# A change to a kernel

A Trainium2 kernel in raw Bass. Each change is traced through the code before it is run; then its result is given, and at the end why.

## The inputs

The reference program's inputs, by name, type and shape:

~~~text
x: float32 [6250, 128]
src: int32 [100000]
dst: int32 [100000]
edge_attr_64: float32 [100000, 64]
edge_weight: float32 [100000]
L1_gnn_ln_g: float32 [128]
L1_gnn_ln_b: float32 [128]
L1_gnn_W_l: float32 [128, 128]
L1_gnn_b_l: float32 [128]
L1_gnn_W_r: float32 [128, 128]
L1_gnn_b_r: float32 [128]
L1_gnn_att: float32 [8, 16]
L1_gnn_bias: float32 [128]
L2_gnn_W1: float32 [320, 128]
L2_gnn_b1: float32 [128]
L2_gnn_W2: float32 [128, 128]
L2_gnn_b2: float32 [128]
L2_gnn_Wn: float32 [128, 128]
L2_gnn_bn: float32 [128]
L2_gnn_gamma: float32 [128]
L2_gnn_beta: float32 [128]
L3_gnn_w_self: float32 [128, 128]
L3_gnn_b_self: float32 [128]
L3_gnn_w_neigh: float32 [128, 128]
L3_gnn_b_neigh: float32 [128]
L3_gnn_w_id: float32 [128, 128]
L3_gnn_b_id: float32 [128]
L3_gnn_a_low: float32 [128, 1]
L3_gnn_ab_low: float32 [1]
L3_gnn_a_high: float32 [128, 1]
L3_gnn_ab_high: float32 [1]
L3_gnn_a_id: float32 [128, 1]
L3_gnn_ab_id: float32 [1]
~~~

## The kernel

This version passes the check below. Parts that the changes do not touch are left out, as marked.

~~~python
from contextlib import ExitStack
import concourse.bass as bass
from concourse import mybir
F32 = mybir.dt.float32
I32 = mybir.dt.int32
U32 = mybir.dt.uint32
U8 = mybir.dt.uint8
BF16 = mybir.dt.bfloat16
ALU = mybir.AluOpType
ACT = mybir.ActivationFunctionType
AX_X = mybir.AxisListType.X
NODES, EDGES, D, REL, HEADS = 6250, 100000, 128, 64, 8
P = 128
HC = D // HEADS
TQ = 4
NIT = 14
QB = 14
NQ = NIT * QB
NT = NQ * TQ
EPAD = NT * P
CH = 7
TP = NT // CH
NB = -(-NODES // P)
NPAD = NB * P
BT = 7
NBAT = NB // BT
QE = TQ * P
UNDER_WAY = 42
WRING = 7
RING = 2 * WRING
FILLS = WRING
# ... lines 32 to 34 left out
ROWW = D + 2 * HEADS
# ... lines 36 to 41 left out
EPS = 1e-5
LRANK, SLOT, WEIGHT, FIRST = range(4)
# ... lines 44 to 47 left out
ONEHOT_LEAD = 5
GATHER_QUADS = 4
PE_QUADS, DVE_QUADS, SP_QUADS = 4, 7, 4
# ... lines 51 to 54 left out
def gnn_program(nc, x, src_e, dst_t, prev_t, next_t, dst_e, last_row, weight_e, rel_t,
# ... lines 56 to 59 left out
    with ExitStack() as ctx:
        def sb(name, shape, dt=F32):
            return ctx.enter_context(nc.sbuf_tensor(name, shape, dt))
        def sem(name):
            return ctx.enter_context(nc.semaphore(name))
# ... lines 65 to 82 left out
        rec = sb("rec", [P, NT, 4])
# ... lines 84 to 92 left out
        w_lr, w_ab = sb("w_lr", [P, 2 * D]), sb("w_ab", [P, 2 * D])
        biases, bias_parts = sb("biases", [3, 5 * D]), sb("bias_parts", [P, 5 * D], BF16)
        b_lr, b_u, b_n = biases[:, 0:2 * D], biases[:, 2 * D:3 * D], biases[:, 3 * D:5 * D]
        b_lr_parts, b_u_parts, b_n_parts = (bias_parts[:, f:t] for f, t in ((0, 2 * D), (2 * D, 3 * D), (3 * D, 5 * D)))
        ones_b, lnb3 = sb("ones_b", [P, P], BF16), sb("lnb3", [P, 3])
# ... lines 98 to 101 left out
        biasg_b, b2_b, gamma_b, beta_b = (sb(n, [P, D]) for n in ("biasg_b", "b2_b", "gamma_b", "beta_b"))
# ... lines 103 to 118 left out
        onehot = quads[:].rearrange("p r (t e) -> p r t e", e=P)
# ... lines 120 to 131 left out
        msg = sb("msg", [P, 2, TQ, ROWW])
        rdr = msg[:].rearrange("p r t f -> p (r t f)")[:, 0:BT * P]
# ... lines 134 to 143 left out
        y7, x7, h7, ht7 = (nodes[:, k * BT:(k + 1) * BT, :] for k in range(4))
        nt7 = sb("nt7", [P, BT, D])
# ... lines 146 to 153 left out
                3: work[:, NB * D:NB * D + WRING * QE].rearrange("p (r f) -> p r f", f=D)}
        def quad_rows(l, q):
            s = q % RING
            of, s = (g, s) if s < WRING else (more[l], s - WRING)
            return of[:, s * TQ:(s + 1) * TQ, :]
        bst = sb("bst", [P, BT, 6])
        mv = sb("mv", [P, 2, BT, 2])
        var, std, rstd, nshift = (sb(n, [P, 2, BT]) for n in ("var", "std", "rstd", "nshift"))
        nwt2 = sb("nwt2", [P, 2, BT])
        nwt = nwt2[:, 0]
        rden = sb("rden", [P, BT, HEADS])
        z_id, z_mix = sb("z_id", [P, 5, BT]), sb("z_mix", [P, 5, BT * 2])
        hist = sb("hist", [NB, 8, P])
        histi = sb("histi", [NB, 2, P], I32)
        nlr_s = sb("nlr_s", [NB, P], BF16)
# ... lines 169 to 181 left out
        hilo_i = acc[:, 2 * NT:4 * NT].bitcast(I32).rearrange("p (k t) -> p k t", k=2)
        lrank_b = nview(nt7, TP, BF16)[:, 0:CH * P].rearrange("p (c e) -> p c e", e=P)
        tsm = sb("tsm", [TP, 12, CH])
# ... lines 185 to 190 stand in the diff
            if len(bank) == 4:
                both_sums = ctx.enter_context(nc.psum_tensor("bank4_5", [P, 2, 512], F32))
                bank += [both_sums[:, 0, :], both_sums[:, 1, :]]
# ... lines 194 to 200 left out
        tables_in, src_in, x_in, weights_in = (sem(n) for n in ("tables_in", "src_in", "x_in", "weights_in"))
        consts_made, zeros_made, zeroed = sem("consts_made"), sem("zeros_made"), sem("zeroed")
        prep_pe, prep_dve, rows_ready, rows_saved, rank0_in = (
            sem(n) for n in ("prep_pe", "prep_dve", "rows_ready", "rows_saved", "rank0_in"))
        pool_step, offs_ready = sem("pool_step"), sem("offs_ready")
        tables_kept, lrow_in = sem("tables_kept"), sem("lrow_in")
        block_in, nlr_in = ([sem(f"{n}{s}") for s in range(2)] for n in ("block_in", "nlr_in"))
        rdr_in, first_blocks = sem("rdr_in"), sem("first_blocks")
        pair_done, pair_read = sem("pair_done"), sem("pair_read")
        sel_ready, flips_done, rows_copied, sums_done, sums_read = (
            sem(n) for n in ("sel_ready", "flips_done", "rows_copied", "sums_done", "sums_read"))
        gathered = [sem(f"gathered{s}") for s in range(RING)]
        partial_done, partial_copied, banks_cleared = (sem(n) for n in ("partial_done", "partial_copied", "banks_cleared"))
        partial_stored = [sem(f"partial_stored{r}") for r in range(2)]
        onehot_ready, slots_equal, scan_ahead, bias_added = (
            sem(n) for n in ("onehot_ready", "slots_equal", "scan_ahead", "bias_added"))
        hist_ready, hist_done, hist_pe, hist_dve = (sem(n) for n in ("hist_ready", "hist_done", "hist_pe", "hist_dve"))
        loaded = {l: [sem(f"loaded{l}_{s}") for s in range(WRING)] for l in (1, 2)}
        expanded = {l: sem(f"expanded{l}") for l in (1, 2)}
        onehot_t_ready = {l: sem(f"onehot_t_ready{l}") for l in (1, 2)}
        slope_ready, leaky_ready, alpha_done, alpha_copied, scan_done, max_t_done = (
            sem(n) for n in ("slope_ready", "leaky_ready", "alpha_done", "alpha_copied", "scan_done", "max_t_done"))
        ex_ready, weighted = sem("ex_ready"), sem("weighted")
        hidden_ready, hidden_used, messages_ready = (sem(n) for n in ("hidden_ready", "hidden_used", "messages_ready"))
        tails_in, last_tails_in, heads_in, chain_pe, chain_dve, chain_act, chain_out = (
            sem(n) for n in ("tails_in", "last_tails_in", "heads_in", "chain_pe", "chain_dve", "chain_act", "chain_out"))
        node_rows, node_rows_read = [sem(f"node_rows{s}") for s in range(SUMS_RING)], sem("node_rows_read")
        var_ready, std_ready = sem("var_ready"), sem("std_ready")
        norm_ready, xt_done, xt_copied, z_done, node_out = (
            sem(n) for n in ("norm_ready", "xt_done", "xt_copied", "z_done", "node_out"))
        half_done, half_split = sem("half_done"), sem("half_split")
        first_states_kept = sem("first_states_kept")
        rel_cleared = sem("rel_cleared")
        rows_stored, rank_scattered = ([sem(f"{n}{s}") for s in range(2)] for n in ("rows_stored", "rank_scattered"))
        state_kept, state_stored = sem("state_kept"), sem("state_stored")
# ... lines 236 to 241 stand in the diff
        def sweep(stages, beside=None):
            most = max(lead for _, lead in stages)
            for i in range(-most, NQ):
# ... lines 245 to 265 left out
        def states(b):
            if isinstance(b, int):
                return xa[:, b * BT:(b + 1) * BT, :]
            return xa[:, bass.ds(b * BT, BT), :]
        def loaded_values(engine, table, first, count, top):
            _, values = nc.values_load_multi_w_load_instructions(
                table[0:1, first:first + count], engines=[engine], min_val=0, max_val=top,
# ... lines 273 to 291 left out
        def _(sp):
# ... lines 293 to 298 left out
            loads = [
                (w_lr[:, 0:D], W_l), (w_lr[:, D:], W_r), (w_ab[:, 0:D], W1[0:D, :]), (w_ab[:, D:], W1[D:2 * D, :]),
                (b_lr[:, 0:D], bcast(b_l, 3)), (b_lr[:, D:], bcast(b_r, 3)), (lng[:], col(ln_g)), (lnb[:], col(ln_b)),
                (attc[:], col(att.rearrange("h c -> (h c)"))), (b1c[:], col(b1)), (w1c[0:REL, :], W1[2 * D:, :]),
                (w2_s[:], W2), (wn_s[:], Wn), (b_u, bcast(bn, 3)),
                (biasg_b[:], bcast(bias, P)), (b2_b[:], bcast(b2, P)), (gamma_b[:], bcast(gamma, P)), (beta_b[:], bcast(beta, P)),
# ... lines 305 to 328 left out
            sp.dma_start(part_d[0:ZROWS, :].rearrange("(p r) f -> p r f", p=P),
                         zeros[:, 0:ROWW].unsqueeze(1).broadcast_to([P, 7, ROWW])).then_inc(zeroed, 16)
            for to in (xr_d, b_d):
                sp.dma_start(to[0:XROWS, :].rearrange("(p r) f -> p r f", p=P),
                             zeros[:, 0:D].unsqueeze(1).broadcast_to([P, XROWS // P, D])).then_inc(zeroed, 16)
# ... lines 334 to 344 left out
            def load_blocks(at):
                b, layer = at % NBAT, (0, 2, 3)[at // NBAT]
                first = loaded_values(mybir.EngineType.SP, block_rank, b * BT, BT, NPAD)
# ... lines 348 to 351 left out
                for r in range(BT):
                    sp.dma_start(wins[:, at % 2, r, :], acc[:, bass.ds(first[r], P)]).then_inc(block_in[at % 2], 16)
# ... lines 354 to 359 left out
            def load_windows(l, by_rank):
                held, by_rank = [], by_rank.bitcast(U8).rearrange("r e -> (r e)")
                def stage(n, q):
# ... lines 363 to 366 left out
                    for t in range(TQ):
                        first = held[i % SP_QUADS * TQ + t]
# ... lines 369 to 403 left out
        def _(pool):
# ... lines 405 to 430 left out
            def gather_quads(l, table):
                rows_used, before = ((partial_done, FILLS), (weighted, 2), (expanded[2], WRING), (partial_done, FILLS + 3 * NQ))[l]
# ... lines 433 to 435 left out
                for i in range(NQ):
                    if i % GATHER_QUADS == 0 and i + GATHER_QUADS > RING:
                        pool.wait_ge(rows_used, before + i + GATHER_QUADS - RING)
# ... lines 439 to 444 left out
            def chain():
                early = (CH - 1) * TP // TQ
                def rows_in(buf, idx, c, quads_in, done):
                    pool.indirect_dma_start(buf[:, c, :], None, part_d[0:ZROWS + quads_in * QE, :],
                                            bass.IndirectOffsetOnAxis(idx[:, c:c + 1].bitcast(U32), 0)).then_inc(done, 16)
# ... lines 450 to 480 left out
            def select(layer, b):
# ... lines 482 to 484 left out
                if layer == 2:
                    if b == 0:
                        pool.wait_ge(partial_done, FILLS + 3 * NQ)
                    pool.tensor_scalar(sel[:, at % 2].rearrange("p r n -> p (r n)"), nlr[:, at % 2, :], iota_col[:, 0:1],
                                       None, ALU.is_equal).then_inc(sel_ready, 1)
# ... lines 490 to 524 left out
        def _(pe):
            def mm(to, lhsT, rhs, start=True, stop=True):
                return nc.tensor.matmul(to, lhsT, rhs, start=start, stop=stop, skip_group_check=True)
# ... lines 528 to 542 left out
            mm(bank[4][0:TP, CH:2 * CH], ones[0:TP, 0:TP], tsm[:, 0, :]).then_inc(prep_pe, 1)
# ... lines 544 to 549 left out
            last.then_inc(prep_pe, 1)
# ... lines 551 to 561 left out
            def sum_ranks(l, rows_of, rows_ready):
                held = []
                def stage(n, q):
# ... lines 565 to 571 left out
                    if i < len(PARTIAL_BANKS[l]):
                        pe.wait_ge(onehot_ready, at + 1)
# ... lines 574 to 577 left out
                    for t in range(TQ):
                        if t == TQ - 1 and l == 3 and i + 1 < NQ:
                            pe.wait_ge(gathered[(i + 1) % RING], quad_gathered(l, i + 1))
                        last = mm(to[:, bass.ds(off[t], P) if t else slice(0, P)], rows_of(l, q, t), onehot[:, r, t, :], start=t == 0, stop=t == TQ - 1)
# ... lines 582 to 585 left out
            def count(n, q):
                i, r = n * QB + q, q % WRING
                pe.wait_ge(hist_ready, i + 1)
                for t in range(TQ):
                    if t == TQ - 1 and i + 1 >= COUNT_LEAD:
                        pe.wait_ge(gathered[(i + 1 - COUNT_LEAD) % RING], quad_gathered(0, i + 1 - COUNT_LEAD))
                    last = mm(bank[3][0:NB, 0:P], hilo1[:, r, t, HI, 0:NB], hilo1[:, r, t, LO, :], start=False, stop=False)
# ... lines 593 to 598 left out
            def chain_sums():
                w, per = D + HEADS, 3
                for c2 in range(CH):
                    to = bank[c2 // per][0:TP, (c2 % per) * w:(c2 % per + 1) * w]
                    for c in range(c2 + 1):
                        last = mm(to, chain_m[:, c2 * (c2 + 1) // 2 + c, :], tails[:, c, 0:w],
# ... lines 605 to 617 left out
            def select_sums(at, base, bias_row=None):
                pe.wait_ge(rows_copied, at + 1)
                pe.wait_ge(sel_ready, at + 1)
                pe.wait_ge(sums_read, at + 1)
                for r in range(BT):
                    to = bank[base + r // 4][:, (r % 4) * D:(r % 4 + 1) * D]
                    last = mm(to, sel[:, at % 2, r, :], rows[:, at % 2, r, :], stop=bias_row is None)
                    if bias_row is not None:
                        last = mm(to, ones_b[:], bias_row, start=False)
                last.then_inc(sums_done, 1)
            def tables_on_pe(m, q):
                if not is_batch(m, NIT // 2 - 1):
# ... lines 630 to 636 stand in the diff
                if q == STEP_TABLES + 3:
                    pe.wait_ge(hist_dve, 2)
                    flip(bank[2][0:1, P + 2 * NB:P + 3 * NB], htot[:, 1:2])
# ... lines 640 to 643 left out
            sweep([(sum_ranks(0, gathered_rows, None), 0), (count, COUNT_LEAD)], tables_on_pe)
# ... lines 645 to 652 left out
            def project_pairs(b, banks, w, bias):
                for k in range(4):
# ... lines 655 to 663 left out
                    for m, r in enumerate(blocks):
                        at = to[:, m * wide:(m + 1) * wide]
                        last = mm(at, ht7[:, r, :], w[:, f0:f0 + wide], stop=bias is None)
                        if bias is not None:
                            last = mm(at, ones_b[:], bias[:, f0:f0 + wide], start=False)
# ... lines 669 to 674 left out
            for b in range(NBAT):
                pe.wait_ge(norm_ready, b + 1)
                pe.wait_ge(xt_copied, b + 1)
                to_columns(h7, D, 2).then_inc(xt_done, 1)
# ... lines 679 to 683 left out
                project_pairs(b, (6, 7), w_lr, b_lr_parts)
            def expand_gat(n, q):
# ... lines 686 to 690 left out
                for t in range(TQ):
# ... lines 692 to 695 left out
                    last = mm(bank[r][:, t * P:(t + 1) * P], win[:, s * TQ + t, :], onehot_t[:, r, t * P:(t + 1) * P],
                              start=False)
                last.then_inc(expanded[1], 1)
            def scores(n, q):
                i, r = n * QB + q, q % 2
                pe.wait_ge(leaky_ready, i + 3)
                for t in range(TQ):
                    last = mm(bank[(3, 6)[r]][0:TQ * HEADS, 0:P], att_q[:, t, :], hid[:, r, t * P:(t + 1) * P],
                              start=t == 0, stop=t == TQ - 1)
                last.then_inc(alpha_done, 1)
            def maxima_t(n, q):
# ... lines 707 to 710 left out
                mm(bank[2][:, 0:2 * TQ * HEADS], tops[:, r, :], less_top[:]).then_inc(max_t_done, 1)
# ... lines 712 to 723 left out
            for b in range(NBAT, 2 * NBAT):
                pe.wait_ge(norm_ready, b + 1)
                pe.wait_ge(xt_copied, b + 1)
                to_columns(h7, D, 0).then_inc(xt_done, 1)
# ... lines 728 to 761 left out
            def own_projections(b, q):
                if q == STEP_FLIP:
# ... lines 764 to 766 left out
                    to_columns(x7, D, 0).then_inc(xt_done, 1)
# ... lines 768 to 801 left out
        def _(act):
            act.sem_inc(partial_copied, FILLS)
            act.sem_inc(alpha_copied, 2)
            act.sem_inc(ex_ready, 2)
# ... lines 806 to 811 left out
            act.sem_inc(sums_read, 1)
# ... lines 813 to 828 left out
            def clear(l, i):
                nc.scalar.copy(partial_bank(l, i)[:, P:QE].rearrange("p (t e) -> p t e", e=P),
                               zeros[:, 0:P].unsqueeze(1).broadcast_to([P, TQ - 1, P])).then_inc(banks_cleared, 1)
# ... lines 832 to 854 left out
            def root(count, k=0):
                act.wait_ge(var_ready, count + 1)
                nc.scalar.activation(std[:, k], var[:, k], ACT.Sqrt).then_inc(std_ready, 1)
            def columns_out(done, base=0):
                act.wait_ge(xt_done, done + 2)
                act.wait_ge(z_done, done + 1)
                nc.scalar.copy(ht7[:, 0:4, :], bank[base][:, :].rearrange("p (r n) -> p r n", n=P))
                return nc.scalar.copy(ht7[:, 4:BT, :], bank[base + 1][:, 0:3 * P].rearrange("p (r n) -> p r n", n=P))
# ... lines 863 to 885 left out
            def copy_rows(at):
                act.wait_ge(flips_done, at + 1)
                if at >= 2:
                    act.wait_ge(sums_done, at)
                nc.scalar.copy(rows[:, at % 2, 0:4, :], bank[0][:, :].rearrange("p (r f) -> p r f", f=D))
                nc.scalar.copy(rows[:, at % 2, 4:BT, :],
                               bank[1][:, 0:3 * D].rearrange("p (r f) -> p r f", f=D)).then_inc(rows_copied, 1)
            def apply_norm(of, to, k, count, done, free=None):
                act.wait_ge(scale_ready, count + 1)
                if free is not None:
                    act.wait_ge(free[0], free[1])
                for r in range(BT):
                    last = nc.scalar.activation(to[:, r, :], of[:, r, :], ACT.Identity, bias=nshift[:, k, r:r + 1],
                                                scale=rstd[:, k, r:r + 1])
                last.then_inc(done, 1)
            act.wait_ge(prep_dve, 3)
            clear_first(0)
            sweep([(clear_again(0), 0)])
            act.wait_ge(hist_dve, 3)
            act.wait_ge(zeroed, 16 * 3)
            def first_std(b):
                act.wait_ge(var_ready, b + 1)
                nc.scalar.activation(std[:], var[:], ACT.Sqrt).then_inc(std_ready, 1)
            def first_norm(b):
                apply_norm((y7, x7)[b % 2], h7, 1, b, norm_ready, (xt_done, b + 1))
            nc.scalar.activation(std[:, 0], ones[:, 0:BT], ACT.Sqrt)
            copy_rows(0)
            copy_rows(1)
            first_std(0)
            first_norm(0)
            copy_rows(2)
            for b in range(NBAT):
# ... lines 918 to 925 left out
                if b + 3 < NBAT:
                    copy_rows(b + 3)
# ... lines 928 to 933 left out
                i, r = n * QB + q, q % 2
                act.wait_ge(alpha_done, i + 3)
                nc.scalar.copy(alpha_t[:, r, :], bank[(3, 6)[r]][0:TQ * HEADS, 0:P]).then_inc(alpha_copied, 1)
# ... lines 937 to 944 stand in the diff
            nc.scalar.activation(cexp[:, 0], cexp[:, 0], ACT.Exp)
            nc.scalar.activation(cexp[:, 1], cexp[:, 1], ACT.Exp)
            nc.scalar.activation(cexp[:, 2], cexp[:, 2], ACT.Exp).then_inc(chain_act, 1)
            root(NBAT)
            columns_out(NBAT).then_inc(xt_copied, 1)
            for b in range(NBAT, 2 * NBAT):
                rows_out(b, (2, 3, 4, 5), a_d)
                if b + 1 < 2 * NBAT:
                    root(b + 1)
# ... lines 954 to 959 left out
            clear_first(2)
            sweep([(load_columns(2), WRING + 1), (hidden, 2), (clear_again(2), 0)])
# ... lines 962 to 968 stand in the diff
                              x7[:]).then_inc(state_stored, 16)
                nc.scalar.copy(states(b), x7[:]).then_inc(state_kept, 1)
            copy_rows(NBAT)
# ... lines 972 to 988 stand in the diff
                if k == 0:
                    nc.scalar.activation(z[:, 2, :], z[:, 1, :], ACT.Sqrt).then_inc(exp_ready, 1)
                else:
                    nc.scalar.activation(z[:, 2, :], z[:, 1, :], ACT.Exp, scale=(1.0, -1.0)[k - 1]).then_inc(exp_ready, 1)
            def split(b, k, c):
                z = bank[OWN_BANKS[k % 2]][:, 0:c * 2 * D].rearrange("p (r f) -> p r f", f=2 * D)
                nc.scalar.copy(own[:, bass.ds(b * BT + 2 * k, c), :], z[:, :, 0:D])
                return nc.scalar.activation(y7[:, 2 * k:2 * k + c, :], z[:, :, D:], ACT.Relu)
            def own_columns(b, q):
# ... lines 998 to 1005 left out
                if q == STEP_SPLIT2:
# ... lines 1007 to 1010 left out
                    nc.scalar.activation(h7[:], y7[:], ACT.Square).then_inc(split_ready, 1)
# ... lines 1012 to 1038 left out
            def results(b):
                apply_norm(y7, x7, 0, 3 * NBAT + b, out_ready, (out_stored, 16 + 16 * b))
                act.wait_ge(out_ready, b + 1)
                act.dma_start(out[b * BT * P:(b + 1) * BT * P, :].rearrange("(j k) f -> k j f", k=P),
                              x7[:]).then_inc(out_stored, 16)
            def mix_step(b):
# ... lines 1045 to 1047 left out
                first = is_batch(b, 0)
                if not first:
                    root(4 * NBAT + b - 1)
                squares(b)
                gates(b)
                if not first:
# ... lines 1054 to 1060 left out
        def _(dve):
# ... lines 1062 to 1097 left out
            dve.wait_ge(prep_pe, 1)
# ... lines 1099 to 1107 left out
            v.tensor_tensor(slotf, lrank, tsm[:, 4, :].unsqueeze(2).broadcast_to([TP, CH, P]), ALU.add)
# ... lines 1109 to 1129 left out
            dve.wait_ge(prep_pe, 2)
            for field, k in ((SLOT, 0), (FIRST, 2), (LRANK, 4)):
                v.tensor_copy(rec[:, 0:4 * TP, field], bank[k][:, 0:4 * TP])
                v.tensor_copy(rec[:, 4 * TP:NT, field], bank[k + 1][:, 0:3 * TP])
            v.tensor_copy(rec[:, :, WEIGHT], wcol)
# ... lines 1135 to 1140 left out
            v.tensor_tensor(offs[:].rearrange("o (q t) -> o q t", t=TQ), rank0[:].rearrange("o (q t) -> o q t", t=TQ),
                            rank0[:].rearrange("o (q t) -> o q t", t=TQ)[:, :, 0:1].broadcast_to([1, NQ, TQ]),
# ... lines 1143 to 1148 left out
            def of_tiles(table, width, i, field):
                return table[:, bass.ds(i * TQ, TQ), field].unsqueeze(2).broadcast_to([P, TQ, width])
            def every_tile(width, i, field, table=rec):
                return (iota_ps[:, 0:width].unsqueeze(1).broadcast_to([P, TQ, width]), of_tiles(table, width, i, field))
# ... lines 1153 to 1167 left out
            def equal_slots(l, lead):
                def stage(n, q):
                    i, to = n * QB + q, q % ONEHOT_RING[l]
                    sums_added(l, i - lead)
                    v.tensor_tensor(onehot[:, to], *every_tile(P, i, LRANK), ALU.is_equal).then_inc(onehot_ready, 1)
                return stage
# ... lines 1174 to 1182 stand in the diff
                v.tensor_tensor(onehot[:, to], *every_tile(P, i, SLOT), ALU.is_equal).then_inc(onehot_ready, 1)
            def hist_one_hots(n, q):
                i, to = n * QB + q, q % WRING
                dve.wait_ge(hist_done, i + 1)
                shape = [P, TQ, 2, P]
                v.tensor_tensor(hilo1[:, to], iota_ps.unsqueeze(1).unsqueeze(1).broadcast_to(shape),
                                hilo[:, i * TQ:(i + 1) * TQ, :].unsqueeze(3).broadcast_to(shape),
                                ALU.is_equal).then_inc(hist_ready, 1)
            def transposed_one_hots(l, per_quad):
                def stage(n, q):
                    i, r, s = n * QB + q, q % 2, q % WRING
                    dve.wait_ge(loaded[l][s], 16 * per_quad * (uses(n, q, WRING) + 1))
                    v.tensor_scalar(onehot_t[:, r, :], lrb[:, s, :], iota_col[:, 0:1], None,
                                    ALU.is_equal).then_inc(onehot_t_ready[l], 1)
                return stage
            def norm_stats(of, k=0):
                for r in range(BT):
                    v.bn_stats(bst[:, r, :], of[:, r, :])
                dve.drain()
                for r in range(BT):
                    v.bn_aggr(mv[:, k, r, :], bst[:, r, :])
                dve.drain()
                v.tensor_scalar(var[:, k], mv[:, k, :, 1], EPS, None, ALU.add).then_inc(var_ready, 1)
            def norm_scale(count, k=0):
                r1 = rstd[:, k]
                dve.wait_ge(std_ready, count + 1)
                v.reciprocal(r1, std[:, k])
# ... lines 1210 to 1212 left out
                v.tensor_tensor(nwt, nwt, var[:, k], ALU.mult)
# ... lines 1214 to 1216 left out
            def norm_shift(count, k=0):
                norm_scale(count, k)
                v.scalar_tensor_tensor(out=nshift[:, k], in0=mv[:, k, :, 0], scalar=-1.0, in1=rstd[:, k],
                                       op0=ALU.mult, op1=ALU.mult)
                dve.drain()
                dve.sem_inc(scale_ready, 1)
            def layer_norm(to, of, count):
                norm_stats(of)
                norm_scale(count)
                for r in range(BT):
                    v.tensor_scalar(to[:, r, :], of[:, r, :], mv[:, 0, r, 0:1], rstd[:, 0, r:r + 1], ALU.subtract, ALU.mult)
                dve.drain()
            def bc7(v2):
                return v2.unsqueeze(1).broadcast_to([P, BT, D])
            def tables(m, q):
                if not is_batch(m, NIT // 2 - 1):
                    return
                if q == STEP_WEIGHTS:
                    dve.wait_ge(weights_in, 16 * N_WEIGHTS)
                    v.tensor_copy(lnb3[:], lnb[:, 0:1].broadcast_to([P, 3])).then_inc(prep_dve, 1)
                high = nview(nt7, 3)[:, 0:5 * D]
# ... lines 1238 to 1244 stand in the diff
                    for t in range(TQ):
                        v.tensor_scalar(att_q[:, t, t * HEADS:(t + 1) * HEADS], hmask[:], attc[:, 0:1], None, ALU.mult)
                    k = TQ * HEADS
# ... lines 1248 to 1283 left out
                if q == STEP_TABLES + 2:
# ... lines 1285 to 1308 left out
                    v.reciprocal(hist[:, 7, :], hist[:, 7, :])
# ... lines 1310 to 1323 left out
            sweep([(accumulate(0, ONEHOT_LEAD), 0), (weighted_ranks, ONEHOT_LEAD), (hist_one_hots, HIST_LEAD)], tables)
            dve.wait_ge(x_in, 16)
            dve.wait_ge(partial_done, FILLS + NQ)
            def first_windows(layer):
                first = loaded_values(mybir.EngineType.DVE, block_rank, 0, BT, NPAD)
                at = NBAT * layer
                dve.drain()
                for r in range(BT):
                    last = v.tensor_copy(wins[:, at % 2, r, :], acc[:, bass.ds(first[r], P)])
                    if r in (3, BT - 1):
                        last.then_inc(first_blocks, 1)
            def select(at):
# ... lines 1336 to 1338 left out
                v.tensor_scalar(sel[:, at % 2].rearrange("p r n -> p (r n)"), nlr[:, at % 2, :], iota_col[:, 0:1],
                                None, ALU.is_equal).then_inc(sel_ready, 1)
# ... lines 1341 to 1343 left out
            for b in range(NBAT):
                y = (y7, x7)[b % 2]
# ... lines 1346 to 1353 left out
                last.then_inc(sums_read, 1)
                dve.drain()
                for r in range(BT):
                    v.bn_stats(bst[:, r, :], y[:, r, :])
                dve.drain()
                for r in range(BT):
                    v.bn_aggr(mv[:, 0, r, :], bst[:, r, :])
                dve.drain()
                v.tensor_scalar(var[:, 0], mv[:, 0, :, 1], EPS, None, ALU.add)
                v.tensor_scalar(var[:, 1], mv[:, 0, :, 1], 1.0 + EPS, EPS * EPS, ALU.mult, ALU.add).then_inc(var_ready, 1)
                dve.wait_ge(std_ready, b + 1)
                if b >= 1:
                    dve.wait_ge(norm_ready, b)
                v.reciprocal(rstd[:], std[:])
                dve.drain()
                v.scalar_tensor_tensor(out=nwt2[:], in0=rstd[:], scalar=-0.5, in1=rstd[:], op0=ALU.mult, op1=ALU.mult)
                dve.drain()
                v.tensor_tensor(nwt2[:], nwt2[:], var[:], ALU.mult)
                dve.drain()
                v.scalar_tensor_tensor(out=rstd[:], in0=nwt2[:], scalar=1.5, in1=rstd[:], op0=ALU.add, op1=ALU.mult)
                dve.drain()
                v.scalar_tensor_tensor(out=nshift[:, 1], in0=mv[:, 0, :, 0], scalar=-1.0, in1=rstd[:, 1],
                                       op0=ALU.mult, op1=ALU.mult)
                dve.drain()
                dve.sem_inc(scale_ready, 1)
                if b + 2 < NBAT:
                    select(b + 2)
                for r in range(BT):
                    v.tensor_scalar(xa[:, b * BT + r, :], y[:, r, :], mv[:, 0, r, 0:1], rstd[:, 0, r:r + 1],
                                    ALU.subtract, ALU.mult)
                dve.drain()
            dve.sem_inc(first_states_kept, 1)
            dve.wait_ge(pair_read, 4 * NBAT)
            v.tensor_copy(iota_ps, iota_row[:])
# ... lines 1388 to 1393 stand in the diff
            v.tensor_tensor(penc[:, 1, 0:NT - 1], lrow[0:HEADS, 1:], lrow[0:HEADS, 0:NT - 1], ALU.not_equal)
            for c2 in range(CH):
                for c in range(c2 + 1):
                    v.tensor_scalar(chain_m[:, c2 * (c2 + 1) // 2 + c, :], lrow[:, c2 * TP:(c2 + 1) * TP],
                                    dlast[:, c:c + 1], None, ALU.is_equal)
# ... lines 1399 to 1409 left out
            def run_maxima(n, q):
# ... lines 1411 to 1413 left out
                v.tensor_tensor_scan(fwd, pen[:, s, 0, :], alpha, -BIG, ALU.add, ALU.max).then_inc(scan_ahead, 1)
                dve.wait_ge(scan_ahead, i + 1)
                v.tensor_tensor_scan(seg_max[:, r, ::-1], pen[:, s, 1, ::-1], fwd[:, ::-1],
# ... lines 1417 to 1427 stand in the diff
            sweep([(weigh, 1), (leaky, 4), (run_maxima, 3), (one_hots, 2), (transposed_one_hots(1, TQ + 2), 6)])
            tail_m, head_m = tails[:, :, D + HEADS:], heads[:, :, D + HEADS:]
            dve.wait_ge(chain_pe, 1)
# ... lines 1431 to 1440 left out
            top = bank[5][0:TP, 0:CH * HEADS].rearrange("p (c h) -> p c h", h=HEADS)
            v.tensor_tensor(cexp[:, 0], tail_m, top, ALU.subtract)
            v.tensor_tensor(cexp[:, 3], head_m, top, ALU.max)
            dve.drain()
            v.tensor_tensor(cexp[:, 1], top, cexp[:, 3], ALU.subtract)
# ... lines 1446 to 1451 left out
            def over_channels(k, c0, c1):
                return cexp[:, k, c0:c1, :].unsqueeze(3).broadcast_to([TP, c1 - c0, HEADS, HC])
# ... lines 1454 to 1469 left out
            for b in range(NBAT):
# ... lines 1471 to 1474 left out
                v.reciprocal(rden[:], rden[:])
                dve.drain()
                v.tensor_tensor(y7[:].rearrange("p b (h c) -> p b h c", c=HC),
                                sums[:, :, 0:D].rearrange("p b (h c) -> p b h c", c=HC),
                                rden[:].unsqueeze(3).broadcast_to([P, BT, HEADS, HC]), ALU.mult).then_inc(node_rows_read, 1)
                dve.drain()
                v.tensor_tensor(y7[:], y7[:], bc7(biasg_b[:]), ALU.add)
                dve.drain()
                v.tensor_scalar(y7[:], y7[:], 0.0, None, ALU.max)
                dve.drain()
                v.scalar_tensor_tensor(out=y7[:], in0=states(b), scalar=2.0, in1=y7[:], op0=ALU.mult, op1=ALU.add)
                dve.drain()
                dve.wait_ge(xt_done, NBAT + b + 1)
                layer_norm(h7, y7, NBAT + b)
                v.tensor_copy(states(b), h7[:])
# ... lines 1490 to 1496 left out
            def messages(n, q):
                i, r = n * QB + q, q % 2
                dve.wait_ge(hidden_used, i + 3)
                to = msg[:, r, :, 0:D]
                v.tensor_tensor(to, bank[2 + r][:, :].rearrange("p (t f) -> p t f", f=D),
                                b2_b[:].unsqueeze(1).broadcast_to([P, TQ, D]), ALU.add).then_inc(bias_added, 1)
# ... lines 1503 to 1508 stand in the diff
                    dve.wait_ge(centred, b)
                for k in range(2):
                    c = (4, 3)[k]
                    last = v.scalar_tensor_tensor(
# ... lines 1513 to 1543 stand in the diff
                dve.sem_inc(exp_wanted, 1)
            def score(z, k, count):
                ab = ab_b[:, 2:3] if k == 1 else ab_b[:, 0:2]
                dve.wait_ge(exp_ready, count + 1)
                v.reciprocal(z[:, 3, :], z[:, 2, :])
# ... lines 1549 to 1555 left out
                v.reciprocal(z[:, 3, :], z[:, 3, :])
# ... lines 1557 to 1559 left out
                v.tensor_tensor(z[:, 0, :].rearrange("p (b k) -> p b k", k=k), z[:, 0, :].rearrange("p (b k) -> p b k", k=k),
                                ab.unsqueeze(1).broadcast_to([P, BT, k]), ALU.add)
# ... lines 1562 to 1566 left out
            def elu(z, count):
                dve.wait_ge(exp_ready, count + 2)
# ... lines 1569 to 1572 left out
            def sigmoid(z, count):
                dve.wait_ge(exp_ready, count + 3)
                v.tensor_scalar(z[:, 3, :], z[:, 2, :], 1.0, None, ALU.add)
                dve.drain()
                v.reciprocal(z[:, 3, :], z[:, 3, :])
# ... lines 1578 to 1580 left out
            def own_gate(b, q):
                if q == STEP_STATES:
                    dve.wait_ge(xt_done, 2 * NBAT + b + 1)
                    v.tensor_copy(x7[:], states(b)).then_inc(norm_ready, 1)
                if q == STEP_DOTS:
                    dve.wait_ge(split_ready, b + 2)
                    v.tensor_tensor(nt7[:], y7[:], bc7(a_b[:, 2 * D:]), ALU.mult)
                    v.tensor_reduce(z_id[:, 1, :], h7[:], AX_X, ALU.add)
                    dve.drain()
                    v.tensor_reduce(z_id[:, 0, :], nt7[:], AX_X, ALU.add)
# ... lines 1591 to 1595 left out
                if q == STEP_MIX:
                    sigmoid(z_id, 3 * b)
                    v.tensor_tensor(y7[:], y7[:], z_id[:, 3, :].unsqueeze(2).broadcast_to([P, BT, D]), ALU.mult)
                    dve.drain()
                    v.tensor_tensor(states(b), states(b), y7[:], ALU.add)
# ... lines 1601 to 1603 left out
            dve.wait_ge(state_kept, NBAT)
            sweep([(accumulate(3, ONEHOT_LEAD), 0), (equal_slots(3, ONEHOT_LEAD), ONEHOT_LEAD)], own_gate)
            parts = "p b (k f) -> p (b k) f"
            def dots(b):
                dve.wait_ge(mix_copied, b + 2)
                v.tensor_tensor(mix_a, mix, a_b[:, 0:2 * D].unsqueeze(1).broadcast_to([P, BT, 2 * D]), ALU.mult)
                dve.drain()
                v.tensor_reduce(z_mix[:, 0, :], mix_a.rearrange(parts, k=2), AX_X, ALU.add)
            def gates(b):
                count = 3 * NBAT + 3 * b
# ... lines 1614 to 1674 left out
~~~

## The check

Each version is built for the chip and then run in the instruction-level simulator with its race detector on. The run must end, and the outputs must be finite and agree with the reference within bounds. A version can fail by a data race, a semaphore race, a deadlock, NaN or inf, wrong values, a read of memory that it has not written, or a refusal by the build. The simulator fills memory that was never written with NaN and refuses most reads of bytes that still belong to an earlier tile. The race detector takes semaphore waits and drains, with what follows from them, as order. Queue order serves between TensorE's matmuls and transposes, except in the row-tile case below; on another engine it does not order a compute instruction's write after an earlier compute instruction's read, whatever the distance. It also counts as data races, when nothing orders them, two engines on one PSUM bank and 32-partition quadrant, reads included; two matmuls from different row tiles of one tiling mode into one bank and quadrant; and two Pool instructions in which different Q7 cores both read or both write the same 16 partitions, the cores being counted from each operand's start partition. A wait on an engine's compute instruction covers its earlier compute instructions. Most reads of SBUF or PSUM bytes last written under another tensor's name are refused, padding included.

## Change 1, to the kernel above

~~~diff
--- before.py
+++ after.py
@@ -185,6 +185,7 @@
         rank0_s = sb("rank0_s", [TP, CH], I32)
         tail0_i = sb("tail0_i", [TP, 2, CH], I32)
         xr0_i = sb("xr0_i", [NB, P], I32)
+        sums_h = (h7, ht7)
         both_sums = None
         bank = []
         while len(bank) < 8:
@@ -236,6 +237,8 @@
         scale_ready, centred, applied, split_ready = (sem(n) for n in ("scale_ready", "centred", "applied", "split_ready"))
         mix_copied, square_ready, mix_read, exp_wanted, exp_ready = (
             sem(n) for n in ("mix_copied", "square_ready", "mix_read", "exp_wanted", "exp_ready"))
+        inner_stats, outer_stats, residual_step, inner_step, outer_step = (
+            sem(n) for n in ("inner_stats", "outer_stats", "residual_step", "inner_step", "outer_step"))
         out_ready, out_stored = sem("out_ready"), sem("out_stored")
         def uses(n, q, ring):
             return (QB // ring) * n + q // ring
@@ -630,7 +633,7 @@
                     return
                 if q == STEP_WEIGHTS + 1:
                     pe.wait_ge(prep_dve, 4)
-                    mm(bank[1][0:3, 0:2 * D], lnb3[:], w_lr[:]).then_inc(prep_pe, 1)
+                    mm(bank[2][0:3, 0:2 * D], lnb3[:], w_lr[:]).then_inc(prep_pe, 1)
                 if q == STEP_TABLES + 1:
                     pe.wait_ge(hist_dve, 1)
                     mm(bank[2][0:NB, 0:2], tri[0:NB, 0:NB], htot[:]).then_inc(hist_pe, 1)
@@ -937,8 +940,8 @@
             def exponentials(n, q):
                 i, r = n * QB + q, q % 2
                 act.wait_ge(max_t_done, i + 3)
-                nc.scalar.activation(msg[:, r, :, D:D + HEADS], bank[2][:, 0:TQ * HEADS].rearrange("p (t h) -> p t h", h=HEADS),
-                                     ACT.Exp).then_inc(ex_ready, 1)
+                weights = bank[2][:, 0:TQ * HEADS]
+                nc.scalar.activation(weights, weights, ACT.Exp).then_inc(ex_ready, 1)
             sweep([(slopes, 4), (copy_scores, 3), (put_partials, 0),
                    (load_columns(1), WRING + 1), (exponentials, 2)])
             act.wait_ge(chain_dve, 2)
@@ -962,7 +965,7 @@
             def inner_norm(b):
                 apply_norm(y7, nt7, 0, NBAT + (0 if b == 0 else 2 * b - 1), centred)
             def new_states(b):
-                apply_norm(h7, x7, 1, NBAT + (2 * NBAT - 1 if b == NBAT - 1 else 2 * b + 2), applied,
+                apply_norm(sums_h[b % 2], x7, 1, NBAT + (2 * NBAT - 1 if b == NBAT - 1 else 2 * b + 2), applied,
                            (state_stored, 16 + 16 * b))
                 act.wait_ge(applied, b + 2)
                 act.dma_start(x3_d[b * BT * P:(b + 1) * BT * P, :].rearrange("(j k) f -> k j f", k=P),
@@ -972,17 +975,16 @@
             copy_rows(NBAT + 1)
             root(2 * NBAT)
             inner_norm(0)
-            for b in range(1, NBAT - 1):
+            for b in range(1, NBAT):
                 root(2 * NBAT + 2 * b - 1)
-                copy_rows(NBAT + b + 1)
+                if b + 1 < NBAT:
+                    copy_rows(NBAT + b + 1)
                 inner_norm(b)
                 root(2 * NBAT + 2 * b, 1)
-                new_states(b - 1)
-            root(2 * NBAT + 2 * (NBAT - 1) - 1)
-            inner_norm(NBAT - 1)
-            root(2 * NBAT + 2 * (NBAT - 1), 1)
+                if b >= 2:
+                    new_states(b - 2)
+            root(2 * NBAT + 2 * NBAT - 1, 1)
             new_states(NBAT - 2)
-            root(2 * NBAT + 2 * NBAT - 1, 1)
             new_states(NBAT - 1)
             def gate(z, k, count):
                 act.wait_ge(exp_wanted, count + 1)
@@ -1174,9 +1176,12 @@
             def weighted_ranks(n, q):
                 i, to = n * QB + q, q % ONEHOT_RING[0]
                 sums_added(0, i - ONEHOT_LEAD)
-                v.tensor_tensor(onehot[:, to], *every_tile(P, i, LRANK), ALU.is_equal).then_inc(slots_equal, 1)
+                equal = bank[1][:, :].rearrange("p (t e) -> p t e", e=P)
+                if 1 <= i <= ONEHOT_LEAD:
+                    dve.wait_ge(onehot_ready, i)
+                v.tensor_tensor(equal, *every_tile(P, i, LRANK), ALU.is_equal).then_inc(slots_equal, 1)
                 dve.wait_ge(slots_equal, i + 1)
-                v.tensor_tensor(onehot[:, to], onehot[:, to], of_tiles(rec, P, i, WEIGHT), ALU.mult).then_inc(onehot_ready, 1)
+                v.tensor_tensor(onehot[:, to], equal, of_tiles(rec, P, i, WEIGHT), ALU.mult).then_inc(onehot_ready, 1)
             def one_hots(n, q):
                 i, to = n * QB + q, q % ONEHOT_RING[1]
                 dve.wait_ge(partial_done, FILLS + NQ + i + 1 - ONEHOT_RING[1])
@@ -1238,7 +1243,7 @@
                 rest, middle = (nview(out7, 3)[:, k * 5 * D:(k + 1) * 5 * D] for k in range(2))
                 if q == STEP_WEIGHTS + 2:
                     dve.wait_ge(prep_pe, 3)
-                    v.tensor_tensor(b_lr, b_lr, bank[1][0:3, 0:2 * D], ALU.add)
+                    v.tensor_tensor(b_lr, b_lr, bank[2][0:3, 0:2 * D], ALU.add)
                     v.tensor_scalar(w_lr[:], w_lr[:], lng[:, 0:1], None, ALU.mult)
                     v.memset(att_q[:], 0.0)
                     dve.drain()
@@ -1388,6 +1393,7 @@
             dve.wait_ge(lrow_in, 16)
             dve.wait_ge(rows_saved, 16 * (2 + 2 * CH))
             v.tensor_copy(lrow, lrow_i)
+            v.memset(rec[:, :, WEIGHT], 1.0)
             v.memset(penc, -BIG)
             dve.drain()
             v.tensor_tensor(penc[:, 0, 1:], lrow[0:HEADS, 1:], lrow[0:HEADS, 0:NT - 1], ALU.not_equal)
@@ -1417,11 +1423,12 @@
                                      -BIG, ALU.add, ALU.max).then_inc(scan_done, 1)
             def weigh(n, q):
                 i, r, s = n * QB + q, q % 2, q % WRING
-                top = bank[2][:, TQ * HEADS:2 * TQ * HEADS]
                 dve.wait_ge(ex_ready, i + 3)
-                v.tensor_tensor(msg[:, r, :, D + HEADS:], top.rearrange("p (t h) -> p t h", h=HEADS),
-                                of_tiles(rec, HEADS, i, FIRST), ALU.mult)
-                exr = msg[:, r, :, D:D + HEADS]
+                v.tensor_tensor(msg[:, r, :, D:].rearrange("p t (k h) -> p t k h", k=2),
+                                bank[2][:, 0:2 * TQ * HEADS].rearrange("p (k t h) -> p t k h", k=2, h=HEADS),
+                                rec[:, i * TQ:(i + 1) * TQ, WEIGHT:FIRST + 1].unsqueeze(3).broadcast_to([P, TQ, 2, HEADS]),
+                                ALU.mult)
+                exr = bank[2][:, 0:TQ * HEADS].rearrange("p (t h) -> p t h", h=HEADS)
                 v.tensor_tensor(msg[:, r, :, 0:D].rearrange("p t (h c) -> p t h c", c=HC),
                                 quad_rows(1, q).rearrange("p t (h c) -> p t h c", c=HC),
                                 exr.unsqueeze(3).broadcast_to([P, TQ, HEADS, HC]), ALU.mult).then_inc(weighted, 1)
@@ -1503,6 +1510,31 @@
                 dve.wait_ge(bias_added, i + 1)
                 v.tensor_scalar(to, to, 0.0, None, ALU.max).then_inc(messages_ready, 1)
             sweep([(messages, 1), (transposed_one_hots(2, TQ + 2), 3), (accumulate(2, 2), 0), (equal_slots(2, 2), 2)])
+            def inverse_of_std(k, count, step):
+                dve.wait_ge(std_ready, count + 1)
+                v.reciprocal(rstd[:, k], std[:, k]).then_inc(step, 1)
+            def minus_half_square(k, step, done):
+                dve.wait_ge(step, done + 1)
+                v.scalar_tensor_tensor(out=nwt2[:, k], in0=rstd[:, k], scalar=-0.5, in1=rstd[:, k],
+                                       op0=ALU.mult, op1=ALU.mult).then_inc(step, 1)
+            def times_variance(k, step, done):
+                dve.wait_ge(step, done + 2)
+                v.tensor_tensor(nwt2[:, k], nwt2[:, k], var[:, k], ALU.mult).then_inc(step, 1)
+            def inverse_once_more(k, step, done):
+                dve.wait_ge(step, done + 3)
+                v.scalar_tensor_tensor(out=rstd[:, k], in0=nwt2[:, k], scalar=1.5, in1=rstd[:, k],
+                                       op0=ALU.add, op1=ALU.mult).then_inc(step, 1)
+            def mean_shift(k, step, done):
+                dve.wait_ge(step, done + 4)
+                v.scalar_tensor_tensor(out=nshift[:, k], in0=mv[:, k, :, 0], scalar=-1.0, in1=rstd[:, k],
+                                       op0=ALU.mult, op1=ALU.mult).then_inc(scale_ready, 1)
+            def variance(k, step, done):
+                dve.wait_ge(step, done + 1)
+                for r in range(BT):
+                    last = v.bn_aggr(mv[:, k, r, :], bst[:, r, :])
+                last.then_inc(step, 1)
+                dve.wait_ge(step, done + 2)
+                v.tensor_scalar(var[:, k], mv[:, k, :, 1], EPS, None, ALU.add).then_inc(var_ready, 1)
             def updated(b):
                 dve.wait_ge(sums_done, NBAT + b + 2)
                 if b >= 1:
@@ -1513,31 +1545,84 @@
                         out=y7[:, 4 * k:4 * k + c, :], in0=bank[2 + k][:, 0:c * D].rearrange("p (r f) -> p r f", f=D),
                         scalar=0.0, in1=xa[:, b * BT + 4 * k:b * BT + 4 * k + c, :], op0=ALU.max, op1=ALU.add)
                 last.then_inc(sums_read, 1)
-                dve.drain()
-                norm_stats(y7)
+            def inner_rows(b, first, end):
+                for r in range(first, end):
+                    if r == 0:
+                        dve.wait_ge(sums_read, NBAT + b + 2)
+                    last = v.bn_stats(bst[:, r, :], y7[:, r, :])
+                    if r == BT - 1:
+                        last.then_inc(inner_stats, 1)
             def scaled(b):
                 dve.wait_ge(centred, b + 1)
-                dve.wait_ge(applied, b + 1)
-                v.tensor_tensor(h7[:], nt7[:], bc7(gamma_b[:]), ALU.mult)
-                dve.drain()
+                if b >= 2:
+                    dve.wait_ge(applied, b)
+                v.tensor_tensor(sums_h[b % 2], nt7[:], bc7(gamma_b[:]), ALU.mult).then_inc(residual_step, 1)
+            def shifted(b):
+                h = sums_h[b % 2]
+                dve.wait_ge(residual_step, 3 * b + 1)
+                v.tensor_tensor(h, h, bc7(beta_b[:]), ALU.add).then_inc(residual_step, 1)
             def residual(b):
-                v.tensor_tensor(h7[:], h7[:], bc7(beta_b[:]), ALU.add)
-                dve.drain()
-                v.tensor_tensor(h7[:], h7[:], states(b), ALU.add)
-                dve.drain()
-                norm_stats(h7, 1)
+                h = sums_h[b % 2]
+                dve.wait_ge(residual_step, 3 * b + 2)
+                v.tensor_tensor(h, h, states(b), ALU.add).then_inc(residual_step, 1)
+            def outer_rows(b, first, end):
+                for r in range(first, end):
+                    if r == 0:
+                        dve.wait_ge(residual_step, 3 * b + 3)
+                    last = v.bn_stats(bst[:, r, :], sums_h[b % 2][:, r, :])
+                    if r == BT - 1:
+                        last.then_inc(outer_stats, 1)
             first_windows(1)
-            updated(0)
-            norm_shift(2 * NBAT)
-            for b in range(1, NBAT):
-                updated(b)
-                scaled(b - 1)
-                norm_shift(2 * NBAT + 2 * b - 1)
-                residual(b - 1)
-                norm_shift(2 * NBAT + 2 * b, 1)
-            scaled(NBAT - 1)
-            residual(NBAT - 1)
-            norm_shift(2 * NBAT + 2 * NBAT - 1, 1)
+            for b in range(NBAT + 2):
+                inner, before, outer = b < NBAT, 0 <= b - 1 < NBAT, 0 <= b - 2
+                done_i, done_o = 4 * b, 4 * (b - 2)
+                count_i = 2 * NBAT + (0 if b == 0 else 2 * b - 1)
+                count_o = 2 * NBAT + (2 * NBAT - 1 if b - 2 == NBAT - 1 else 2 * (b - 2) + 2)
+                if inner:
+                    updated(b)
+                if outer:
+                    inverse_of_std(1, count_o, outer_step)
+                if inner:
+                    inner_rows(b, 0, 2)
+                if outer:
+                    minus_half_square(1, outer_step, done_o)
+                if inner:
+                    inner_rows(b, 2, 5)
+                if outer:
+                    times_variance(1, outer_step, done_o)
+                if inner:
+                    inner_rows(b, 5, BT)
+                if outer:
+                    inverse_once_more(1, outer_step, done_o)
+                if before:
+                    scaled(b - 1)
+                if outer:
+                    mean_shift(1, outer_step, done_o)
+                if inner:
+                    variance(0, inner_stats, 2 * b)
+                if before:
+                    shifted(b - 1)
+                    residual(b - 1)
+                if inner:
+                    inverse_of_std(0, count_i, inner_step)
+                if before:
+                    outer_rows(b - 1, 0, 2)
+                if inner:
+                    minus_half_square(0, inner_step, done_i)
+                if before:
+                    outer_rows(b - 1, 2, 4)
+                if inner:
+                    times_variance(0, inner_step, done_i)
+                if before:
+                    outer_rows(b - 1, 4, 6)
+                if inner:
+                    inverse_once_more(0, inner_step, done_i)
+                if before:
+                    outer_rows(b - 1, 6, BT)
+                if inner:
+                    mean_shift(0, inner_step, done_i)
+                if before:
+                    variance(1, outer_stats, 2 * (b - 1))
             def squared_norm(z):
                 v.tensor_scalar(z[:, 1, :], z[:, 1, :], 1e-34, None, ALU.max)
                 dve.drain()
~~~

### Trace

1. Hunks in order.
- `sums_h = (h7, ht7)`: two SBUF buffers for the residual sums.
- Five new step semaphores.
- The `lnb3` product moves from `bank[1]` to `bank[2]` columns 0:256, on PE and in its DVE reader.
- `exponentials`: ACT now works in place in `bank[2]` columns 0:32.
- `new_states` reads `sums_h[b % 2]`; the ACT schedule around `root`, `inner_norm` and `new_states` changes.
- `weighted_ranks`: the equality result goes to `bank[1]`, then into `onehot`.
- `rec[:, :, WEIGHT]` is set to 1.0; `weigh` multiplies both halves in one op.
- The DVE update phase is pipelined over `range(NBAT + 2)`, with semaphores in place of drains.

2. `weighted_ranks` has one `equal` buffer. Does `equal` for quad i wait for the multiply of quad i-1? For i = 1..5 `dve.wait_ge(onehot_ready, i)` does it. From i = 6 the order must come from `accumulate(0, ONEHOT_LEAD)` or `sums_added`, whose bodies are left out. The read after the write closes by `dve.wait_ge(slots_equal, i + 1)`. The multiply has one PSUM input, which is legal. Later order stays unseen, so no fault is claimed.

3. `bank[2]` takes the `lnb3` product. PE waits `prep_dve` 4 and DVE waits `prep_pe` 3 before the read; a drain follows it. The histogram matmul waits `hist_dve` 1. The step constants are left out; the printed lines show no overlap.

4. `exponentials` in place: ACT waits `max_t_done`, rewrites columns 0:32 (fp32, legal for ScalarE), then raises `ex_ready`. `weigh` waits `ex_ready, i + 3` before reading all 64 columns. Can PE refill `bank[2]` too early? DVE already read columns 32:64 in an op without an increment, and the old reader of those columns was followed by the op that raises `weighted`. The same increment now sits on the last reader of the bank. PE's own wait is left out.

5. `weigh` shapes: msg `[P, 4, 2, 8]`, bank `(k t h)` = 2*4*8 = 64 columns, rec `WEIGHT:FIRST + 1` = fields 2:4. k = 0 gives exp*1.0 and k = 1 gives top*FIRST. The memset comes before `dve.drain()`, so 1.0 is in place. This closes.

6. `var_ready` and `std_ready`, base 14 (NBAT = 7). DVE order of variances: inner 0 is index 14; iteration b gives inner b at 14+2b-1, then outer b-1 at 14+2b; iteration 7 gives outer 6 at 27. ACT: `root(14)`, then 14+2b-1 and 14+2b for b = 1..6, then `root(27, 1)`. They match, as do `count_i` and `count_o` (b = 8: 14+13 = 27).

7. `scale_ready`, base 7. DVE order: inner 0 (0), inner 1 (1), outer 0 (2), inner 2 (3), ... outer 4 (10), inner 6 (11), outer 5 (12), outer 6 (13). `new_states` asks for 2b+2, and 13 for b = 6. Counts match.

8. Deadlock? DVE iteration 3 runs `scaled(2)`, which waits `applied` 2, the value after `new_states(0)` given the starting 1 implied by `act.wait_ge(applied, b + 2)`. ACT reaches that in its loop b = 2 after `root(18, 1)`, whose variance comes at the end of DVE iteration 2. Iteration 7 waits `applied` 6, from `new_states(4)` in ACT loop 6, which needs outer 4's scale from DVE iteration 6. No cycle is seen.

9. `sums_h`: `scaled(b)` rewrites the buffer of b-2 after `applied >= b`, which covers `new_states(b-2)`'s reads. `nt7`: `inner_norm(b)` writes after scale index 2b-1, raised after `scaled(b-1)` on DVE, and a wait covers earlier instructions. `y7`: `wait_ge(centred, b)`. `bst`: `inner_rows(b)` rewrites it after outer b-2's aggregation in iteration b-1; the later `inner_step` waits there cover that only up to their own instruction, but `inverse_of_std(1, ...)` in iteration b waits for the root of outer b-2, which follows its `var_ready` and so its `bn_aggr`. This closes.

10. `x7` on ACT. `new_states(b)` ends with `nc.scalar.copy(states(b), x7[:]).then_inc(state_kept, 1)`, a read of `x7`. The next `new_states` writes `x7` through `apply_norm`. What orders that write after the read? Queue order does not under the check. `state_stored, 16 + 16 * b` covers the previous DMA, issued before the copy. `applied` covers the normalisation, also before the copy. Nothing printed waits `state_kept` here.

11. Mid-loop trip, `new_states(1)` then `new_states(2)`: after copy(1) in ACT loop 3 comes `root(14 + 7)` in loop 4; DVE `inverse_of_std(0, 21)` waits for it, then raises scale index 7; `inner_norm(4)` waits for that index. The wait on the root covers copy(1). Ordered.

12. End of the loop: ACT loop 6 ends with `root(26, 1)`, `new_states(4)`. Next `root(27, 1)`, `new_states(5)`. The write in `new_states(5)` waits scale index 12, raised in DVE iteration 7 by `mean_shift(1, ...)` for outer 5. DVE's latest `std_ready` wait by then is for `root(26, 1)`, before copy(4). `scaled(6)` waits only `applied` 6 and `centred` 7, both before copy(4). `root(27, 1)` itself waits a variance of iteration 7, with the same history; its `std_ready` is used in iteration 8, too late for index 12. So the write of `x7` for b = 5 is unordered after copy(4)'s read.

13. `new_states(5)` to `new_states(6)`: the removed order had `root(..., 1)` between them, so DVE's wait on its `std_ready` covered copy(5) before the last scale was raised. Now `root(27, 1)` stands before `new_states(5)`, and scale index 13 depends only on that earlier root. The write of `x7` for b = 6 is therefore also unordered after copy(5)'s read. The DMA's completion does not help: `act.dma_start` is issued ahead of the copy.

14. Could the ScalarE queue itself order these? The Trainium skill's PSUM page calls the ScalarE queue strict FIFO, but its VectorE page shows a ScalarE result read stale by the next op without a semaphore. The check refuses queue order for a write after a read in any case. All lines between the copy and the next `apply_norm` are printed.

15. Weighing: counts and shapes agree, and no cycle appears. Two write-after-read pairs on `x7` in the ACT tail lack any wait, on every schedule. They come after the possible `bank[1]` question of step 2, which would be the same kind of fault. The forecast is a data race between `nc.scalar.copy(states(b), x7[:])` and the next `apply_norm` into `x7`.

Verdict before the run: it fails with a data race (chance of passing: 6 in 100).

### Result

The version failed with a data race.

~~~text
RaceCondition: Single-core race (core 0)
WRITE(rstd) without proper synchronization with prior op READ(rstd) which is Activation instruction #2567, but this WRITE is only synchronized with Activation instructions through #2566.
Prior Instruction I-47290 : ACT Activation wait:S[state_stored]>=16 out=[dt.float32@nodes_set+896:[[3584, 128], [1, 128]]] in=[dt.float32@nodes_set+1792:[[3584, 128], [1, 128]], dt.float32@nshift_set+7:[[14, 128], [1, 1]], dt.float32@rstd_set+7:[[14, 128], [1, 1]], 0] func=ActivationFunctionType.Identity 
Current Instruction I-57912 : DVE Reciprocal wait:S[std_ready]>=19 out=[dt.float32@rstd_set+7:[[14, 128], [1, 7]]] in=[dt.float32@std_set+7:[[14, 128], [1, 7]]]  update:S[outer_step]++1
~~~

## Trying a fix

DVE's `Reciprocal` writes `rstd[:, 1]` after `std_ready` 19: `inverse_of_std(1, 18, outer_step)`, iteration 3, for outer 1. The unfinished reader, Activation #2567, is the first row of `new_states(0)`. ACT loop 2 runs `root(18, 1)` and only then `new_states(0)`, so `std_ready` 19 covers ACT through #2566. The pipelined loop placed the next outer reciprocal before `scaled`, whose `applied` wait comes too late. A repair can make DVE wait `applied` to `b - 1` before that reciprocal; this covers `nshift[:, 1]` too. The inner half needs nothing, as each inner root follows the previous `inner_norm`. Steps 11 to 13 hold and show a separate missing order: the last two `new_states` rewrite `x7` with no wait after the previous copy. `state_kept` supplies that.

~~~diff
--- before.py
+++ after.py
@@ -966,4 +966,6 @@
                 apply_norm(y7, nt7, 0, NBAT + (0 if b == 0 else 2 * b - 1), centred)
             def new_states(b):
+                if b >= 1:
+                    act.wait_ge(state_kept, b)
                 apply_norm(sums_h[b % 2], x7, 1, NBAT + (2 * NBAT - 1 if b == NBAT - 1 else 2 * b + 2), applied,
                            (state_stored, 16 + 16 * b))
@@ -1582,4 +1584,5 @@
                     updated(b)
                 if outer:
+                    dve.wait_ge(applied, b - 1)
                     inverse_of_std(1, count_o, outer_step)
                 if inner:
~~~

At iteration 3 DVE waits `applied` 2, which `new_states(0)` raises after outer 0's scale from iteration 2; at iteration 8 it waits 7, from `new_states(5)`, whose scale and root come from iteration 7. No cycle results. `state_kept` reaches b with copy b-1, if it starts at zero as the later wait for `NBAT` suggests. The counts, `bst`, `mv`, `var` and `nwt2` recount clean. The remaining risk is an unseen user of `ht7` or a race in a later phase. Chance of passing: 84 in 100.

The patched version passed the check.

The run confirms that the patched version passes; it was not run on a chip. The patch cures the `rstd` race. It gives up the overlap of an outer reciprocal, and of the DVE instructions behind it up to `scaled`, with the previous `new_states` normalisation. The `x7` wait was not tested alone; it adds needed order only at b = 5 and 6, and its zero start is a guess at left-out lines. Outer 5's own `root(26, 1)` takes its variance from iteration 6; `root(27, 1)` takes iteration 7's.

## Why change 1 failed

The deciding rule is the check's: of an engine's own compute instructions, a wait on one of them covers only that instruction and earlier ones. In the first kernel `scaled(b)` waited `applied` b + 1 before `norm_shift(..., 1)`, so `new_states(b - 1)` had finished reading. A chip could be harmed too: the Trainium skill's architecture page has engines run in parallel, ordered only by semaphores, so block 0 could be normalised with block 1's `rstd`.

The trace in hindsight. The forecast of a data race was right, but it named another pair than the one reported: step 15 forecasts "a data race between `nc.scalar.copy(states(b), x7[:])` and the next `apply_norm`", while the run stopped at another operand. Step 9 decided this: it covered `sums_h`, `nt7`, `y7` and `bst`, not the small operands that `root`, DVE and `new_states` share.

Step 9 also says "the later `inner_step` waits there"; none is later, since `variance(1, ...)` ends the iteration.

The `x7` pairs of steps 12 and 13 hold by the printed lines; the failing run stopped before them. In the patched version `act.wait_ge(state_kept, b)` orders the copy if the semaphore starts at zero, and no run showed that race.

Steps 2, 3 and 4 rested on left-out lines; the pass settles them for the simulator.

To carry over. When a drained sequence is software-pipelined across engines, check every shared operand, the small ones too (here `rstd`), for a rewrite that comes before the wait covering its last reader; a wait on that reader's predecessor, or one placed later in the iteration, does not protect it.
